# A change to a kernel

A Trainium2 kernel in raw Bass. Each change is traced through the code before it is run; then its result is given, and at the end why.

## The inputs

From the reference program:

~~~python
kernel_name = 'mk_dlrm_tower_d1_rec_r8_1eb9c9'
~~~

The reference program's inputs, by name, type and shape:

~~~text
dense_ctx: float32 [1024, 16]
ids: int32 [1024, 39]
tbl_0: float32 [125000, 16]
tbl_1: float32 [1000, 16]
tbl_2: float32 [1000, 16]
tbl_3: float32 [125000, 16]
tbl_4: float32 [1000, 16]
tbl_5: float32 [125000, 16]
tbl_6: float32 [12500, 16]
tbl_7: float32 [1250, 16]
tbl_8: float32 [1250, 16]
tbl_9: float32 [125000, 16]
tbl_10: float32 [1000, 16]
tbl_11: float32 [1000, 16]
tbl_12: float32 [12500, 16]
tbl_13: float32 [12500, 16]
tbl_14: float32 [12500, 16]
tbl_15: float32 [1000, 16]
tbl_16: float32 [1250, 16]
tbl_17: float32 [125000, 16]
tbl_18: float32 [1000, 16]
tbl_19: float32 [1000, 16]
tbl_20: float32 [125000, 16]
tbl_21: float32 [1000, 16]
tbl_22: float32 [125000, 16]
tbl_23: float32 [1000, 16]
tbl_24: float32 [125000, 16]
tbl_25: float32 [125000, 16]
tbl_26: float32 [12500, 16]
tbl_27: float32 [1000, 16]
tbl_28: float32 [1000, 16]
tbl_29: float32 [125000, 16]
tbl_30: float32 [1000, 16]
tbl_31: float32 [12500, 16]
tbl_32: float32 [1250, 16]
tbl_33: float32 [12500, 16]
tbl_34: float32 [125000, 16]
tbl_35: float32 [12500, 16]
tbl_36: float32 [12500, 16]
tbl_37: float32 [125000, 16]
tbl_38: float32 [125000, 16]
W_top1: float32 [272, 512]
b_top1: float32 [512]
W_top2: float32 [512, 256]
b_top2: float32 [256]
W_top3: float32 [256, 1]
L0_rec_w0: float32 [39, 39, 128]
L0_rec_w1: float32 [39, 64, 128]
L0_rec_w2: float32 [39, 64, 128]
L0_rec_b0: float32 [128]
L0_rec_b1: float32 [128]
L0_rec_b2: float32 [128]
~~~

## The kernel

This version passes the check below.

~~~python
import concourse.bass as bass
from concourse import mybir
FP32 = mybir.dt.float32
FP32R = mybir.dt.float32r
I32 = mybir.dt.int32
ALU = mybir.AluOpType
ACT = mybir.ActivationFunctionType
AX = mybir.AxisListType
B, F, D, S = 1024, 39, 16, 128
HALF = S // 2
CHUNK = 128
CHUNKS = B // CHUNK
QS = 4
SB = CHUNK // QS
N = SB * D
STEPS = CHUNKS * QS
SHIFTS = (F + 1) // 2
SLOTS = S // F
ROWS0 = SLOTS * F
TILES0 = -(-SHIFTS // SLOTS)
LAST0 = (SHIFTS - SLOTS * (TILES0 - 1)) * F
TILES = (F + 1) // 2
LASTT = (F - 2 * (TILES - 1)) * HALF
GT = 2
GROUPS = [(a, a + GT) for a in (*range(0, TILES - 2 * GT, GT), TILES - GT, TILES - 2 * GT)]
NG = len(GROUPS)
TAIL = NG - 2
SPLIT = {1: (0, 1, 2, 3, 6, TAIL), 2: (4, 5, 6, TAIL)}
TWICE = {1: (0, 2, 4, 6), 2: (2, 4, 6)}
POOL_GROUPS = [(0, 4), (4, TILES0)]
G_FIRST = NG
G_STEP = 2 * NG
K_FIRST = len(SPLIT[1])
K_STEP = K_FIRST + len(SPLIT[2])
GATHERS = (26, F)
PAIRS_CUT = 8
RELUS_AFTER = {1: 0, 0: 0, 2: 6}
SUM2_AT = 8
SUM01_AT = 6
RING = 8
HRING = 4
J1, J2, DENSE = 512, 256, 16
MN = 512
def rows_of(layer, tile):
    if layer == 0:
        return LAST0 if tile == TILES0 - 1 else ROWS0
    return LASTT if tile == TILES - 1 else S
def is_split(layer, t):
    if layer == 0:
        return False
    g = next(g for g, (a, b) in enumerate(GROUPS) if a <= t < b)
    return g in SPLIT[layer] and (g != TAIL or t == TILES - 1)
def tile_at(layer, t):
    before = [(l, x) for l in range(3) for x in range(TILES if l else TILES0)]
    before = before[:before.index((layer, t))]
    return sum(is_split(*x) == is_split(layer, t) for x in before)
def build(nc, dense, ids, tables, wa, wb, w1, w2, biases, wt1, bt1, wt2, bt2, wt3, ident, out):
    def sb(name, shape, dt=FP32):
        return nc.alloc_sbuf_tensor(name, shape, dt)
    sem = nc.alloc_semaphore
    x0_dram = nc.dram_tensor("x0_scratch", [STEPS, 2 * F, N], FP32).ap()
    ids_all = sb("ids_all", [CHUNK, CHUNKS, F], I32)
    ids_now = sb("ids_now", [CHUNK, F], I32)
    emb = sb("emb", [CHUNK, F * D])
    x0t = sb("x0t", [F, QS, D, SB])
    eye = sb("eye", [128, 128])
    x0_rep = sb("x0_rep", [ROWS0, N])
    x0_shift = sb("x0_shift", [ROWS0, TILES0, N])
    x0_pair = sb("x0_pair", [S, 2, TILES, N])
    direct01 = sb("direct01", [S, 2, N])
    direct2 = sb("direct2", [S, N])
    logit01 = sb("logit01", [S, B])
    logit2 = sb("logit2", [S, B])
    prod_ptr = nc.sbuf_base
    prod = sb("prod", [S, RING, GT, N])
    low = nc.alloc_sbuf_tensor_at("low", [S, RING, GT, N], FP32R, offset=prod_ptr)
    high = sb("high", [S, HRING, GT, N], FP32R)
    kinds = [is_split(l, t) for l in range(3) for t in range(TILES if l else TILES0)]
    n32, nsp = kinds.count(False), kinds.count(True)
    w_32 = sb("w_32", [S, n32, S])
    w_hi = sb("w_hi", [S, nsp, S], FP32R)
    w_lo = sb("w_lo", [S, nsp, S], FP32R)
    bias = sb("bias", [S, 3])
    bias_t1 = sb("bias_t1", [128, J1 // 128])
    bias_t2 = sb("bias_t2", [128, J2 // 128])
    w_t3 = sb("w_t3", [128, J2 // 128])
    stage = prod[:, :, :, :].rearrange("p r g n -> p (r g n)").rearrange("p (t s) -> p t s", s=S)
    STAGE = {0: 0, 1: 2 * TILES0, 2: 2 * TILES0 + TILES}
    even = x0_pair[:, 0, :, :].rearrange("p t n -> p (t n)")
    odd = x0_pair[:, 1, :, :].rearrange("p t n -> p (t n)")
    w_t1 = even[:, 0:3 * J1].rearrange("p (k j) -> p k j", k=3)
    w_t2 = even[:, 3 * J1:3 * J1 + 4 * J2].rearrange("p (k j) -> p k j", k=4)
    dense_t = even[0:DENSE, 3 * J1 + 4 * J2:3 * J1 + 4 * J2 + B]
    y_row = even[0:1, 3 * J1 + 4 * J2 + B:3 * J1 + 4 * J2 + 2 * B]
    dense_in = even[:, 3 * J1 + 4 * J2 + 2 * B:3 * J1 + 4 * J2 + 2 * B + CHUNKS * DENSE].rearrange(
        "p (c f) -> p c f", f=DENSE)
    h1 = odd[:, 0:4 * B].rearrange("p (m b) -> p m b", m=4)
    h2 = odd[:, 4 * B:6 * B].rearrange("p (m b) -> p m b", m=2)
    z_ps = {l: nc.alloc_psum_tensor(f"z{l}_ps", [S, N], FP32) for l in range(3)}
    tr_ps = [nc.alloc_psum_tensor(f"tr{i}_ps", [S, N], FP32) for i in range(2)]
    x_dup = {l: nc.alloc_psum_tensor(f"x{l}_dup", [S, N], FP32) for l in (1, 2)}
    mlp_ps = list(z_ps.values())
    MR = len(mlp_ps)
    s_ids, s_idsc, s_eye, s_dense = sem("ids_loaded"), sem("ids_copied"), sem("eye_loaded"), sem("dense_loaded")
    s_w, s_bias, s_wz = sem("weights_loaded"), sem("biases_loaded"), sem("weights_zeroed")
    s_xz = sem("x0_pads_zeroed")
    s_ws, s_wp = sem("weights_summed"), sem("weights_ready")
    s_emb = sem("emb_gathered")
    s_tr, s_trc, s_scr = sem("transposed"), sem("transposes_copied"), sem("x0_stored")
    s_shift = sem("shifts_loaded")
    s_pair = [[sem(f"pairs_loaded_{p}_{part}") for part in "ab"] for p in ("even", "odd")]
    s_prod0, s_used0 = sem("layer0_products_ready"), sem("layer0_products_used")
    s_prod, s_used = sem("products_ready"), sem("products_used")
    s_hi, s_lo = sem("high_ready"), sem("low_ready")
    s_z = {l: sem(f"z{l}_ready") for l in range(3)}
    s_x = {1: sem("x1_ready"), 2: sem("x2_ready")}
    s_d = {l: sem(f"direct{l}_ready") for l in range(3)}
    s_sum01, s_sum2 = sem("direct01_summed"), sem("direct2_summed")
    s_wt = sem("mlp_weights_loaded")
    s_dtr, s_dtc = sem("dense_transposed"), sem("dense_copied")
    s_m, s_mr = sem("mlp_product_ready"), sem("mlp_relu_done")
    s_out = sem("y_stored")
    s_pe_note, s_pool_note = sem("transposes_begun"), sem("gathers_begun")
    def layers_of(c, q):
        if c is None:
            return (0, 1)
        return (2,) if q == QS - 1 and isinstance(c, int) and c == CHUNKS - 1 else (0, 2, 1)
    def start_of(c, q, layer):
        if c is None:
            return 0, 0
        g, k = G_FIRST + G_STEP * q + G_STEP * QS * c, K_FIRST + K_STEP * q + K_STEP * QS * c
        return (g, k) if layer in (0, 2) else (g + NG, k + len(SPLIT[2]))
    def step_of(c, q, layer):
        return 0 if c is None else QS * c + (q + (0 if layer == 2 else 1))
    def parity_of(c, q, layer):
        return 0 if c is None else (q + (0 if layer == 2 else 1)) % 2
    def slot_of(c, q, layer):
        last = isinstance(c, int) and c == CHUNKS - 1 and layers_of(c, q) == (2,)
        if c is None or last:
            return start_of(c, q, layer)
        return start_of(0, q, layer)
    block = nc.Block()
    with block:
        @block.sync
        def _(sp):
            sp.dma_start(ids_all[:, :, :], ids.rearrange("(c p) f -> p c f", p=CHUNK)).then_inc(s_ids, 16)
            sp.dma_start(eye[:, :], ident).then_inc(s_eye, 16)
            sp.wait_ge(s_wz, 1)
            full = ROWS0 * (TILES0 - 1)
            sp.dma_start(stage[0:ROWS0, 0:TILES0 - 1, :],
                         wa[0:full, :].rearrange("(t p) s -> p t s", p=ROWS0)).then_inc(s_w, 16)
            sp.dma_start(stage[0:LAST0, TILES0 - 1, :], wa[full:full + LAST0, :]).then_inc(s_w, 16)
            sp.dma_start(stage[F:ROWS0, TILES0, :], wb[F:ROWS0, :]).then_inc(s_w, 16)
            sp.dma_start(stage[0:ROWS0, TILES0 + 1:2 * TILES0 - 1, :],
                         wb[ROWS0:full, :].rearrange("(t p) s -> p t s", p=ROWS0)).then_inc(s_w, 16)
            sp.dma_start(stage[0:LAST0, 2 * TILES0 - 1, :], wb[full:full + LAST0, :]).then_inc(s_w, 16)
            for l, w in ((1, w1), (2, w2)):
                flat = w.rearrange("h k s -> (h k) s")
                n = S * (TILES - 1)
                sp.dma_start(stage[:, STAGE[l]:STAGE[l] + TILES - 1, :],
                             flat[0:n, :].rearrange("(t p) s -> p t s", p=S)).then_inc(s_w, 16)
                sp.dma_start(stage[0:LASTT, STAGE[l] + TILES - 1, :], flat[n:n + LASTT, :]).then_inc(s_w, 16)
            def row(i, r):
                return x0_dram[i, r, :]
            def load_shifts(i):
                for j in range(SLOTS):
                    tiles = len(range(j, SHIFTS, SLOTS))
                    at = row(i, j)
                    sp.dma_start(x0_shift[j * F:(j + 1) * F, 0:tiles, :],
                                 bass.AP(at.tensor, at.offset, [[N, F], [SLOTS * N, tiles], [1, N]])).then_inc(s_shift, 16)
                    sp.dma_start(x0_rep[j * F:(j + 1) * F, :], x0_dram[i, 0:F, :]).then_inc(s_shift, 16)
            def load_pairs(i, parity):
                for part, (t0, t1) in enumerate(((0, PAIRS_CUT), (PAIRS_CUT, TILES))):
                    for j in range(2):
                        tiles = len(range(2 * t0 + j, min(2 * t1, F), 2))
                        at = row(i, 2 * t0 + j)
                        sp.dma_start(x0_pair[j * HALF:(j + 1) * HALF, parity, t0:t0 + tiles, :],
                                     bass.AP(at.tensor, at.offset, [[0, HALF], [2 * N, tiles], [1, N]])
                                     ).then_inc(s_pair[parity][part], 16)
            def chunk(c):
                sp.wait_ge(s_scr, 32 * (c + 1))
                for q in range(QS):
                    i = QS * c + q
                    if not (isinstance(c, int) and i == 0):
                        sp.wait_ge(s_used0, i)
                    load_shifts(i)
                    if not (isinstance(c, int) and i < 2):
                        sp.wait_ge(s_prod, G_STEP * i + (G_FIRST + NG - 2 * G_STEP))
                    load_pairs(i, q % 2)
            sp.wait_ge(s_xz, 1)
            chunk(0)
            with sp.Fori(1, CHUNKS) as c:
                chunk(c)
            sp.wait_ge(s_prod, start_of(CHUNKS - 1, QS - 2, 1)[0])
            sp.dma_start(dense_in, dense.rearrange("(c p) f -> p c f", p=CHUNK)).then_inc(s_dense, 16)
            sp.dma_start(w_t1[:, 0:2, :], wt1[0:2 * S, :].rearrange("(k p) j -> p k j", p=S)).then_inc(s_wt, 16)
            sp.dma_start(w_t1[0:DENSE, 2, :], wt1[2 * S:2 * S + DENSE, :]).then_inc(s_wt, 16)
            sp.dma_start(w_t2, wt2.rearrange("(k p) j -> p k j", p=128)).then_inc(s_wt, 16)
            sp.wait_ge(s_mr, 2 * 4 + 2 * 2 + 2)
            sp.dma_start(out.rearrange("b o -> o b"), y_row[:, :]).then_inc(s_out, 16)
            sp.wait_ge(s_out, 16)
        @block.gpsimd
        def _(pool):
            pool.wait_ge(s_ids, 16)
            def indices(c):
                nc.gpsimd.tensor_copy(ids_now[:, :], ids_all[:, c, :]).then_inc(s_idsc, 1)
                pool.wait_ge(s_idsc, c + 1)
                pool.sem_inc(s_pool_note, 1)
            def gather(f0, f1):
                for f in range(f0, f1):
                    pool.indirect_dma_start(emb[:, f * D:(f + 1) * D], None, tables[f][:, :],
                                            bass.IndirectOffsetOnAxis(ap=ids_now[:, f:f + 1], axis=0)).then_inc(s_emb, 16)
            def store(c):
                pool.wait_ge(s_trc, QS * (c + 1))
                for half in range(2):
                    dst = x0_dram[bass.ds(QS * c, QS), half * F:(half + 1) * F, :]
                    pool.dma_start(dst.rearrange("q f n -> f q n"),
                                   x0t[:, :, :, :].rearrange("f q d b -> f q (d b)")).then_inc(s_scr, 16)
            def products0(step):
                pool.wait_ge(s_shift, 2 * SLOTS * 16 * (step + 1))
                for a, b in POOL_GROUPS:
                    nc.gpsimd.tensor_tensor(x0_shift[:, a:b, :], x0_shift[:, a:b, :],
                                            x0_rep[:, :].unsqueeze(1).to_broadcast([ROWS0, b - a, N]),
                                            ALU.mult).then_inc(s_prod0, 1)
            indices(0)
            gather(0, F)
            store(0)
            products0(0)
            with pool.Fori(0, CHUNKS - 1) as c:
                products0(QS * c + 1)
                pool.wait_ge(s_tr, QS * (c + 1))
                pool.wait_ge(s_emb, 16 * F * (c + 1))
                indices(c + 1)
                gather(0, GATHERS[0])
                products0(QS * c + 2)
                gather(GATHERS[0], GATHERS[1])
                products0(QS * c + 3)
                store(c + 1)
                products0(QS * c + 4)
            for q in range(1, QS):
                products0(QS * (CHUNKS - 1) + q)
        @block.tensor
        def _(pe):
            def transposes(c):
                pe.wait_ge(s_emb, 16 * F * (c + 1))
                rows = emb[:, :].rearrange("b (f d) -> b d f", d=D)
                for r in range(4):
                    if not (isinstance(c, int) and c == 0 and r < 2):
                        pe.wait_ge(s_trc, 4 * c + r - 1)
                    pe.sem_inc(s_pe_note, 1)
                    for d in range(4):
                        last = nc.tensor.transpose(tr_ps[r % 2][0:F, d * CHUNK:(d + 1) * CHUNK],
                                                   rows[:, 4 * r + d, :], eye[:, :])
                    last.then_inc(s_tr, 1)
            def layer(l, c, q, step):
                g0, k0 = start_of(c, q, l)
                sg, sk = slot_of(c, q, l)
                if not (isinstance(step, int) and step == 0):
                    pe.wait_ge(s_d[l], step)
                if l == 0:
                    for g, (a, b) in enumerate(POOL_GROUPS):
                        pe.wait_ge(s_prod0, len(POOL_GROUPS) * step + g + 1)
                        for t in range(a, b):
                            n = rows_of(l, t)
                            last = nc.tensor.matmul(z_ps[l][:, :], w_32[0:n, tile_at(l, t), :], x0_shift[0:n, t, :],
                                                    start=(t == 0), stop=(t == TILES0 - 1))
                    last.then_inc(s_used0, 1)
                    return
                k = 0
                left = sum((3 if rows_of(l, t) > HALF else 2) if is_split(l, t) else 1
                           for t in range(TILES))
                first = [True]
                def product(w, p):
                    nonlocal left
                    left -= 1
                    last = nc.tensor.matmul(z_ps[l][:, :], w, p, start=first[0], stop=(left == 0))
                    first[0] = False
                    return last
                for g, (a, b) in enumerate(GROUPS):
                    slot = (sg + g) % RING
                    if g in SPLIT[l]:
                        hslot = (sk + k) % HRING
                        if g == TAIL:
                            pe.wait_ge(s_prod, g0 + g + 1)
                            for t in range(a, b - 1):
                                product(w_32[0:rows_of(l, t), tile_at(l, t), :], prod[0:rows_of(l, t), slot, t - a, :])
                            at = tile_at(l, b - 1)
                            pe.wait_ge(s_hi, k0 + k + 1)
                            product(w_lo[0:LASTT, at, :], high[0:LASTT, hslot, 0, :])
                            pe.wait_ge(s_lo, k0 + k + 1)
                            last = product(w_hi[:, at, :], high[:, hslot, 0, :])
                        else:
                            pe.wait_ge(s_hi, k0 + k + 1)
                            for t in range(a, b):
                                n, at = rows_of(l, t), tile_at(l, t)
                                product(w_hi[0:n, at, :], high[0:n, hslot, t - a, :])
                                product(w_lo[0:n, at, :], high[0:n, hslot, t - a, :])
                            pe.wait_ge(s_lo, k0 + k + 1)
                            for t in range(a, b):
                                n, at = rows_of(l, t), tile_at(l, t)
                                last = product(w_hi[0:n, at, :], low[0:n, slot, t - a, :])
                        k += 1
                    else:
                        pe.wait_ge(s_prod, g0 + g + 1)
                        for t in range(a, b):
                            n, at = rows_of(l, t), tile_at(l, t)
                            last = product(w_32[0:n, at, :], prod[0:n, slot, t - a, :])
                    last.then_inc(s_used, 1)
            pe.wait_ge(s_eye, 16)
            transposes(0)
            pe.wait_ge(s_wp, 1)
            layer(0, None, 0, 0)
            layer(1, None, 0, 0)
            def body(c, q):
                for l in layers_of(c, q):
                    layer(l, c, q, step_of(c, q, l))
                    if l == 0 and q == 1 and not (isinstance(c, int) and c == CHUNKS - 1):
                        transposes(c + 1)
            with pe.Fori(0, CHUNKS - 1) as c:
                for q in range(QS):
                    body(c, q)
            for q in range(QS):
                body(CHUNKS - 1, q)
            pe.wait_ge(s_dense, 16)
            for r in range(2):
                for j in range(4):
                    last = nc.tensor.transpose(tr_ps[r][0:DENSE, j * CHUNK:(j + 1) * CHUNK],
                                               dense_in[:, 4 * r + j, :], eye[:, :])
                last.then_inc(s_dtr, 1)
            pe.wait_ge(s_wt, 48)
            pe.wait_ge(s_d[2], STEPS)
            pe.wait_ge(s_dtc, 2)
            pe.wait_ge(s_sum01, STEPS + 2)
            pe.wait_ge(s_sum2, STEPS)
            n = 0
            for nb in range(B // MN):
                cols = slice(nb * MN, (nb + 1) * MN)
                for m in range(J1 // 128):
                    if n >= MR:
                        pe.wait_ge(s_mr, n - MR + 1)
                    ps = mlp_ps[n % MR]
                    js = slice(m * 128, (m + 1) * 128)
                    nc.tensor.matmul(ps[:, :], w_t1[:, 0, js], logit01[:, cols], start=True, stop=False)
                    nc.tensor.matmul(ps[:, :], w_t1[:, 1, js], logit2[:, cols], start=False, stop=False)
                    nc.tensor.matmul(ps[:, :], w_t1[0:DENSE, 2, js], dense_t[:, cols],
                                     start=False, stop=True).then_inc(s_m, 1)
                    n += 1
            for nb in range(B // MN):
                cols = slice(nb * MN, (nb + 1) * MN)
                pe.wait_ge(s_mr, 4 * (nb + 1))
                for m in range(J2 // 128):
                    pe.wait_ge(s_mr, n - MR + 1)
                    js = slice(m * 128, (m + 1) * 128)
                    for k in range(4):
                        last = nc.tensor.matmul(mlp_ps[n % MR][:, :], w_t2[:, k, js], h1[:, k, cols],
                                                start=(k == 0), stop=(k == 3))
                    last.then_inc(s_m, 1)
                    n += 1
            for nb in range(B // MN):
                cols = slice(nb * MN, (nb + 1) * MN)
                pe.wait_ge(s_mr, 8 + 2 * (nb + 1))
                pe.wait_ge(s_mr, n - MR + 1)
                for k in range(2):
                    last = nc.tensor.matmul(mlp_ps[n % MR][0:1, :], w_t3[:, k:k + 1], h2[:, k, cols],
                                            start=(k == 0), stop=(k == 1))
                last.then_inc(s_m, 1)
                n += 1
        @block.scalar
        def _(act):
            with nc.allow_non_contiguous_dma("one column of biases"):
                for l in range(3):
                    act.dma_start(bias[:, l:l + 1], biases[l].unsqueeze(1)).then_inc(s_bias, 16)
                act.dma_start(bias_t1[:, :], bt1.rearrange("(m p) -> p m", p=128)).then_inc(s_bias, 16)
                act.dma_start(bias_t2[:, :], bt2.rearrange("(m p) -> p m", p=128)).then_inc(s_bias, 16)
                act.dma_start(w_t3[:, :], wt3.rearrange("(m p) o -> p (m o)", p=128)).then_inc(s_bias, 16)
            def copy_transposes(c):
                if not (isinstance(c, int) and c == 0):
                    act.wait_ge(s_scr, 32 * c)
                for r in range(4):
                    act.wait_ge(s_tr, 4 * c + r + 1)
                    nc.scalar.copy(x0t[:, :, 4 * r:4 * r + 4, :],
                                   tr_ps[r % 2][0:F, :].rearrange("f (d q b) -> f q d b", d=4, q=QS)).then_inc(s_trc, 1)
            def round_high(l, g, c, q):
                g0, k0 = start_of(c, q, l)
                sg, sk = slot_of(c, q, l)
                k = SPLIT[l].index(g)
                a, b = GROUPS[g]
                n = S
                act.wait_ge(s_prod, g0 + g + 1)
                if not (c is None and sk + k < HRING):
                    act.wait_ge(s_used, g0 + g - groups_back(c, q, l, g, HRING) + 1)
                if g == TAIL:
                    nc.scalar.copy(high[0:LASTT, (sk + k) % HRING, 0, :],
                                   prod[0:LASTT, (sg + g) % RING, b - 1 - a, :]).then_inc(s_hi, 1)
                else:
                    nc.scalar.copy(high[0:n, (sk + k) % HRING, 0:b - a, :],
                                   prod[0:n, (sg + g) % RING, 0:b - a, :]).then_inc(s_hi, 1)
            def groups_back(c, q, l, g, back):
                order = [(y, x) for y in (() if c is None else (2, 1)) + layers_of(c, q) if y for x in range(NG)]
                here = at = max(n for n, x in enumerate(order) if x == (l, g))
                while back:
                    at -= 1
                    back -= order[at][1] in SPLIT[order[at][0]]
                return here - at
            def relus(l, groups, step, parity):
                if l == 0:
                    act.wait_ge(s_used0, step + 1)
                else:
                    act.wait_ge(s_used, groups)
                first = isinstance(step, int) and step == 0
                if l < 2:
                    if not first:
                        act.wait_ge(s_prod, G_STEP * step + (G_FIRST - G_STEP + (0 if l == 0 else NG)))
                    nc.scalar.activation(x_dup[l + 1][0:HALF, :], z_ps[l][0:HALF, :], ACT.Relu, bias=bias[0:HALF, l:l + 1])
                    nc.scalar.activation(x_dup[l + 1][HALF:S, :], z_ps[l][0:HALF, :], ACT.Relu,
                                         bias=bias[0:HALF, l:l + 1]).then_inc(s_x[l + 1], 1)
                    act.wait_ge(s_sum01, step + 1)
                    nc.scalar.activation(direct01[l * HALF:(l + 1) * HALF, parity, :], z_ps[l][HALF:S, :], ACT.Relu,
                                         bias=bias[HALF:S, l:l + 1]).then_inc(s_d[l], 1)
                else:
                    if not first:
                        act.wait_ge(s_sum2, step)
                    nc.scalar.activation(direct2[:, :], z_ps[l][:, :], ACT.Relu, bias=bias[:, l:l + 1]).then_inc(s_d[l], 1)
            def flow(layers, c, q, before):
                for l in layers:
                    for g in range(NG if l else 0):
                        if before and g == RELUS_AFTER[before[0]]:
                            relus(*before)
                            if before[0] == 0 and q == 1 and not (isinstance(c, int) and c == CHUNKS - 1):
                                copy_transposes(c + 1)
                            before = None
                        if g in SPLIT[l]:
                            round_high(l, g, c, q)
                    if before:
                        relus(*before)
                    before = (l, start_of(c, q, l)[0] + NG, step_of(c, q, l), parity_of(c, q, l))
            act.wait_ge(s_bias, 96)
            copy_transposes(0)
            flow((0, 1), None, 0, None)
            def body(c, q):
                flow(layers_of(c, q), c, q, (1, start_of(c, q, layers_of(c, q)[0])[0], QS * c + q, q % 2))
            with act.Fori(0, CHUNKS - 1) as c:
                for q in range(QS):
                    body(c, q)
            for q in range(QS):
                body(CHUNKS - 1, q)
            relus(2, start_of(CHUNKS - 1, QS - 1, 2)[0] + NG, STEPS - 1, (STEPS - 1) % 2)
            act.wait_ge(s_prod, start_of(CHUNKS - 1, QS - 2, 1)[0])
            for r in range(2):
                act.wait_ge(s_dtr, r + 1)
                nc.scalar.copy(dense_t[:, r * MN:(r + 1) * MN], tr_ps[r][0:DENSE, :]).then_inc(s_dtc, 1)
            n = 0
            for dst, b_col, m_tiles in ((h1, bias_t1, 4), (h2, bias_t2, 2)):
                for nb in range(B // MN):
                    for m in range(m_tiles):
                        act.wait_ge(s_m, n + 1)
                        nc.scalar.activation(dst[:, m, nb * MN:(nb + 1) * MN], mlp_ps[n % MR][:, :], ACT.Relu,
                                             bias=b_col[:, m:m + 1]).then_inc(s_mr, 1)
                        n += 1
            for nb in range(B // MN):
                act.wait_ge(s_m, n + 1)
                nc.scalar.copy(y_row[:, nb * MN:(nb + 1) * MN], mlp_ps[n % MR][0:1, :]).then_inc(s_mr, 1)
                n += 1
        @block.vector
        def _(dve):
            for t in (TILES0 - 1, TILES0, 2 * TILES0 - 1, STAGE[1] + TILES - 1):
                nc.vector.memset(stage[:, t, :], 0.0)
            nc.vector.memset(stage[:, STAGE[2] + TILES - 1, :], 0.0).then_inc(s_wz, 1)
            nc.vector.memset(x0_shift[:, TILES0 - 1, :], 0.0).then_inc(s_sum01, 2)
            nc.vector.memset(x0_pair[HALF:S, :, TILES - 1, :], 0.0).then_inc(s_xz, 1)
            dve.wait_ge(s_w, 9 * 16)
            nc.vector.tensor_tensor(stage[0:ROWS0, 0:TILES0, :], stage[0:ROWS0, 0:TILES0, :],
                                    stage[0:ROWS0, TILES0:2 * TILES0, :], ALU.add).then_inc(s_ws, 1)
            dve.wait_ge(s_ws, 1)
            def weights_of(split):
                for l in range(3):
                    n = ROWS0 if l == 0 else S
                    for t in range(TILES if l else TILES0):
                        if is_split(l, t) == split:
                            yield stage[0:n, STAGE[l] + t, :], (slice(0, n), tile_at(l, t))
            for raw, at in weights_of(False):
                nc.vector.tensor_copy(w_32[at], raw)
            for raw, at in weights_of(True):
                last = nc.vector.tensor_copy(w_hi[at], raw)
            last.then_inc(s_ws, 1)
            dve.wait_ge(s_ws, 2)
            for raw, at in weights_of(True):
                last = nc.vector.tensor_tensor(w_lo[at], raw, w_hi[at].bitcast(FP32), ALU.subtract)
            last.then_inc(s_ws, 1)
            dve.wait_ge(s_ws, 3)
            for l in (1, 2):
                at = tile_at(l, TILES - 1)
                last = nc.vector.tensor_copy(w_hi[HALF:S, at, :], w_hi[0:HALF, at, :])
            last.then_inc(s_wp, 1)
            dve.wait_ge(s_wp, 1)
            ring = prod[:, :, :, :].rearrange("p r g n -> p (r g) n")
            def products(l, g, groups, c, q, step, parity):
                g0, _ = start_of(c, q, l)
                sg, _ = slot_of(c, q, l)
                a, b = GROUPS[g][0], GROUPS[g + groups - 1][1]
                if not (c is None and g + groups <= RING):
                    dve.wait_ge(s_used, g0 + g + groups - RING)
                slot = (sg + g) % RING
                if g == 0:
                    dve.wait_ge(s_x[l], step + 1)
                for part, first_tile in enumerate((0, PAIRS_CUT)):
                    if l == 1 and a == first_tile:
                        dve.wait_ge(s_pair[parity][part], 16 * (step + 2 - parity))
                nc.vector.tensor_tensor(ring[:, slot * GT:slot * GT + b - a, :], x0_pair[:, parity, a:b, :],
                                        x_dup[l][:, :].unsqueeze(1).to_broadcast([S, b - a, N]),
                                        ALU.mult).then_inc(s_prod, groups)
            def low_parts(l, g, c, q):
                _, k0 = start_of(c, q, l)
                sg, sk = slot_of(c, q, l)
                k = SPLIT[l].index(g)
                a, b = GROUPS[g]
                n = S
                slot = (sg + g) % RING
                dve.wait_ge(s_hi, k0 + k + 1)
                if g == TAIL:
                    hs = (sk + k) % HRING
                    nc.vector.tensor_tensor(high[HALF:S, hs, 0, :], prod[0:LASTT, slot, b - 1 - a, :],
                                            high[0:LASTT, hs, 0, :].bitcast(FP32), ALU.subtract).then_inc(s_lo, 1)
                    return
                nc.vector.tensor_tensor(low[0:n, slot, 0:b - a, :], prod[0:n, slot, 0:b - a, :],
                                        high[0:n, (sk + k) % HRING, 0:b - a, :].bitcast(FP32), ALU.subtract).then_inc(s_lo, 1)
            def sum_direct(src, dst, step, ready, count):
                dve.wait_ge(ready, step + 1)
                nc.vector.tensor_reduce(dst[:, bass.ds(SB * step, SB)], src.rearrange("p (d b) -> p b d", d=D),
                                        AX.X, ALU.add).then_inc(count, 1)
            def flow(layers, c, q):
                due = []
                for l in layers:
                    if l == 0:
                        continue
                    step, parity = step_of(c, q, l), parity_of(c, q, l)
                    g = 0
                    while g < NG:
                        groups = 2 if g in TWICE[l] else 1
                        products(l, g, groups, c, q, step, parity)
                        for at in due:
                            low_parts(*at, c, q)
                        due = [(l, x) for x in range(g, g + groups) if x in SPLIT[l]]
                        g += groups
                        if l == 2 and g == SUM01_AT:
                            sum_direct(direct01[:, parity, :], logit01, step, s_d[1], s_sum01)
                        if l == 1 and g == SUM2_AT and c is not None:
                            sum_direct(direct2[:, :], logit2, step - 1, s_d[2], s_sum2)
            flow((0, 1), None, 0)
            def body(c, q):
                flow(layers_of(c, q), c, q)
            with dve.Fori(0, CHUNKS - 1) as c:
                for q in range(QS):
                    body(c, q)
            for q in range(QS):
                body(CHUNKS - 1, q)
            sum_direct(direct2[:, :], logit2, STEPS - 1, s_d[2], s_sum2)
def kernel(dense_ctx, ids, W_top1, b_top1, W_top2, b_top2, W_top3,
           L0_rec_w0, L0_rec_w1, L0_rec_w2, L0_rec_b0, L0_rec_b1, L0_rec_b2, **tables):
    import numpy as np
    import concourse.bacc as bacc
    from concourse.bass_utils import run_bass_kernel_spmd
    nc = bacc.Bacc("TRN2", target_bir_lowering=False, num_devices=1)
    arrays = {}
    def given(name, a):
        arrays[name] = np.ascontiguousarray(a)
        return nc.dram_tensor(name, arrays[name].shape, mybir.dt.from_np(arrays[name].dtype), kind="ExternalInput").ap()
    h = np.tile(np.arange(F), SHIFTS)
    k = (h + np.repeat(np.arange(SHIFTS), F)) % F
    w0 = np.asarray(L0_rec_w0)
    args = [given("dense_ctx", dense_ctx), given("ids", ids), [given(f"tbl_{f}", tables[f"tbl_{f}"]) for f in range(F)],
            given("w0_hk", w0[h, k]), given("w0_kh", w0[k, h]), given("w1", L0_rec_w1), given("w2", L0_rec_w2),
            [given("b0", L0_rec_b0), given("b1", L0_rec_b1), given("b2", L0_rec_b2)],
            given("w_top1", W_top1), given("b_top1", b_top1), given("w_top2", W_top2), given("b_top2", b_top2),
            given("w_top3", W_top3), given("identity", np.eye(128, dtype=np.float32))]
    out = nc.dram_tensor("y", (B, 1), FP32, kind="ExternalOutput").ap()
    build(nc, *args, out)
    r = run_bass_kernel_spmd(nc, [arrays], core_ids=[0])
    return r.results[0]["y"]
~~~

## The check

Each version is built for the chip and then run in the instruction-level simulator with its race detector on. The run must end, and the outputs must be finite and agree with the reference within bounds. A version can fail by a data race, a semaphore race, a deadlock, NaN or inf, wrong values, a read of memory that it has not written, or a refusal by the build. The simulator fills memory that was never written with NaN and refuses most reads of bytes that still belong to an earlier tile.

## Change 1, to the kernel above

~~~diff
--- before.py
+++ after.py
@@ -28,13 +28,15 @@
 SPLIT = {1: (0, 1, 2, 3, 6, TAIL), 2: (4, 5, 6, TAIL)}
 TWICE = {1: (0, 2, 4, 6), 2: (2, 4, 6)}
 POOL_GROUPS = [(0, 4), (4, TILES0)]
-G_FIRST = NG
+G_FIRST = 2 * NG
 G_STEP = 2 * NG
-K_FIRST = len(SPLIT[1])
+K_FIRST = 2 * len(SPLIT[1])
 K_STEP = K_FIRST + len(SPLIT[2])
-GATHERS = (26, F)
-PAIRS_CUT = 8
-RELUS_AFTER = {1: 0, 0: 0, 2: 6}
+GATHERS = 20
+PAIRS = (0, 6, 12, TILES)
+RELU0_AFTER = 5
+RELU2_AFTER = 6
+TR_AT = 1
 SUM2_AT = 8
 SUM01_AT = 6
 RING = 8
@@ -108,7 +110,7 @@
     s_emb = sem("emb_gathered")
     s_tr, s_trc, s_scr = sem("transposed"), sem("transposes_copied"), sem("x0_stored")
     s_shift = sem("shifts_loaded")
-    s_pair = [[sem(f"pairs_loaded_{p}_{part}") for part in "ab"] for p in ("even", "odd")]
+    s_pair = [[sem(f"pairs_loaded_{p}_{part}") for part in range(len(PAIRS) - 1)] for p in ("even", "odd")]
     s_prod0, s_used0 = sem("layer0_products_ready"), sem("layer0_products_used")
     s_prod, s_used = sem("products_ready"), sem("products_used")
     s_hi, s_lo = sem("high_ready"), sem("low_ready")
@@ -124,21 +126,18 @@
     def layers_of(c, q):
         if c is None:
             return (0, 1)
-        return (2,) if q == QS - 1 and isinstance(c, int) and c == CHUNKS - 1 else (0, 2, 1)
+        return (2,) if q >= QS - 2 and isinstance(c, int) and c == CHUNKS - 1 else (0, 2, 1)
     def start_of(c, q, layer):
         if c is None:
-            return 0, 0
+            return NG * q, len(SPLIT[1]) * q
         g, k = G_FIRST + G_STEP * q + G_STEP * QS * c, K_FIRST + K_STEP * q + K_STEP * QS * c
+        if isinstance(c, int) and c == CHUNKS - 1 and q == QS - 1:
+            return g - NG, k - len(SPLIT[1])
         return (g, k) if layer in (0, 2) else (g + NG, k + len(SPLIT[2]))
     def step_of(c, q, layer):
-        return 0 if c is None else QS * c + (q + (0 if layer == 2 else 1))
-    def parity_of(c, q, layer):
-        return 0 if c is None else (q + (0 if layer == 2 else 1)) % 2
+        return q if c is None else QS * c + (q + (0 if layer == 2 else 2))
     def slot_of(c, q, layer):
-        last = isinstance(c, int) and c == CHUNKS - 1 and layers_of(c, q) == (2,)
-        if c is None or last:
-            return start_of(c, q, layer)
-        return start_of(0, q, layer)
+        return start_of(c if c is None or layers_of(c, q) == (2,) else 0, q, layer)
     block = nc.Block()
     with block:
         @block.sync
@@ -170,7 +169,9 @@
                                  bass.AP(at.tensor, at.offset, [[N, F], [SLOTS * N, tiles], [1, N]])).then_inc(s_shift, 16)
                     sp.dma_start(x0_rep[j * F:(j + 1) * F, :], x0_dram[i, 0:F, :]).then_inc(s_shift, 16)
             def load_pairs(i, parity):
-                for part, (t0, t1) in enumerate(((0, PAIRS_CUT), (PAIRS_CUT, TILES))):
+                for part, (t0, t1) in enumerate(zip(PAIRS, PAIRS[1:])):
+                    if not (isinstance(i, int) and i < 2):
+                        sp.wait_ge(s_prod, G_STEP * i + (G_FIRST - 2 * G_STEP + (NG if t1 == TILES else t1 // GT)))
                     for j in range(2):
                         tiles = len(range(2 * t0 + j, min(2 * t1, F), 2))
                         at = row(i, 2 * t0 + j)
@@ -184,14 +185,12 @@
                     if not (isinstance(c, int) and i == 0):
                         sp.wait_ge(s_used0, i)
                     load_shifts(i)
-                    if not (isinstance(c, int) and i < 2):
-                        sp.wait_ge(s_prod, G_STEP * i + (G_FIRST + NG - 2 * G_STEP))
                     load_pairs(i, q % 2)
             sp.wait_ge(s_xz, 1)
             chunk(0)
             with sp.Fori(1, CHUNKS) as c:
                 chunk(c)
-            sp.wait_ge(s_prod, start_of(CHUNKS - 1, QS - 2, 1)[0])
+            sp.wait_ge(s_prod, start_of(CHUNKS - 1, QS - 2, 2)[0] + NG)
             sp.dma_start(dense_in, dense.rearrange("(c p) f -> p c f", p=CHUNK)).then_inc(s_dense, 16)
             sp.dma_start(w_t1[:, 0:2, :], wt1[0:2 * S, :].rearrange("(k p) j -> p k j", p=S)).then_inc(s_wt, 16)
             sp.dma_start(w_t1[0:DENSE, 2, :], wt1[2 * S:2 * S + DENSE, :]).then_inc(s_wt, 16)
@@ -226,18 +225,19 @@
             gather(0, F)
             store(0)
             products0(0)
+            products0(1)
             with pool.Fori(0, CHUNKS - 1) as c:
-                products0(QS * c + 1)
                 pool.wait_ge(s_tr, QS * (c + 1))
                 pool.wait_ge(s_emb, 16 * F * (c + 1))
                 indices(c + 1)
-                gather(0, GATHERS[0])
+                gather(0, GATHERS)
                 products0(QS * c + 2)
-                gather(GATHERS[0], GATHERS[1])
+                gather(GATHERS, F)
                 products0(QS * c + 3)
                 store(c + 1)
                 products0(QS * c + 4)
-            for q in range(1, QS):
+                products0(QS * c + 5)
+            for q in range(2, QS):
                 products0(QS * (CHUNKS - 1) + q)
         @block.tensor
         def _(pe):
@@ -309,12 +309,13 @@
             pe.wait_ge(s_eye, 16)
             transposes(0)
             pe.wait_ge(s_wp, 1)
-            layer(0, None, 0, 0)
-            layer(1, None, 0, 0)
+            for step in range(2):
+                layer(0, None, step, step)
+                layer(1, None, step, step)
             def body(c, q):
                 for l in layers_of(c, q):
                     layer(l, c, q, step_of(c, q, l))
-                    if l == 0 and q == 1 and not (isinstance(c, int) and c == CHUNKS - 1):
+                    if l == 0 and q == TR_AT and not (isinstance(c, int) and c == CHUNKS - 1):
                         transposes(c + 1)
             with pe.Fori(0, CHUNKS - 1) as c:
                 for q in range(QS):
@@ -396,13 +397,15 @@
                     nc.scalar.copy(high[0:n, (sk + k) % HRING, 0:b - a, :],
                                    prod[0:n, (sg + g) % RING, 0:b - a, :]).then_inc(s_hi, 1)
             def groups_back(c, q, l, g, back):
-                order = [(y, x) for y in (() if c is None else (2, 1)) + layers_of(c, q) if y for x in range(NG)]
+                before = (1,) * q if c is None else (1, 2) if q == QS - 1 and layers_of(c, q) == (2,) else (1,)
+                order = [(y, x) for y in before + layers_of(c, q) if y for x in range(NG)]
                 here = at = max(n for n, x in enumerate(order) if x == (l, g))
                 while back:
                     at -= 1
                     back -= order[at][1] in SPLIT[order[at][0]]
+                assert at >= 0
                 return here - at
-            def relus(l, groups, step, parity):
+            def relus(l, step, parity, groups=None):
                 if l == 0:
                     act.wait_ge(s_used0, step + 1)
                 else:
@@ -410,7 +413,8 @@
                 first = isinstance(step, int) and step == 0
                 if l < 2:
                     if not first:
-                        act.wait_ge(s_prod, G_STEP * step + (G_FIRST - G_STEP + (0 if l == 0 else NG)))
+                        act.wait_ge(s_prod, NG if l == 0 and isinstance(step, int) and step == 1
+                                    else G_STEP * step + (G_FIRST + (-2 * G_STEP if l == 0 else NG - G_STEP)))
                     nc.scalar.activation(x_dup[l + 1][0:HALF, :], z_ps[l][0:HALF, :], ACT.Relu, bias=bias[0:HALF, l:l + 1])
                     nc.scalar.activation(x_dup[l + 1][HALF:S, :], z_ps[l][0:HALF, :], ACT.Relu,
                                          bias=bias[0:HALF, l:l + 1]).then_inc(s_x[l + 1], 1)
@@ -421,31 +425,40 @@
                     if not first:
                         act.wait_ge(s_sum2, step)
                     nc.scalar.activation(direct2[:, :], z_ps[l][:, :], ACT.Relu, bias=bias[:, l:l + 1]).then_inc(s_d[l], 1)
-            def flow(layers, c, q, before):
-                for l in layers:
-                    for g in range(NG if l else 0):
-                        if before and g == RELUS_AFTER[before[0]]:
-                            relus(*before)
-                            if before[0] == 0 and q == 1 and not (isinstance(c, int) and c == CHUNKS - 1):
-                                copy_transposes(c + 1)
-                            before = None
-                        if g in SPLIT[l]:
-                            round_high(l, g, c, q)
-                    if before:
-                        relus(*before)
-                    before = (l, start_of(c, q, l)[0] + NG, step_of(c, q, l), parity_of(c, q, l))
             act.wait_ge(s_bias, 96)
             copy_transposes(0)
-            flow((0, 1), None, 0, None)
+            relus(0, 0, 0)
+            for g in SPLIT[1]:
+                round_high(1, g, None, 0)
+            relus(1, 0, 0, NG)
+            relus(0, 1, 1)
+            for g in SPLIT[1]:
+                round_high(1, g, None, 1)
             def body(c, q):
-                flow(layers_of(c, q), c, q, (1, start_of(c, q, layers_of(c, q)[0])[0], QS * c + q, q % 2))
+                start = start_of(c, q, 2)[0]
+                layers = layers_of(c, q)
+                for g in range(NG):
+                    if g == RELU0_AFTER and 0 in layers:
+                        relus(0, QS * c + (q + 2), q % 2)
+                        if q == TR_AT and not (isinstance(c, int) and c == CHUNKS - 1):
+                            copy_transposes(c + 1)
+                    if g in SPLIT[2]:
+                        round_high(2, g, c, q)
+                if 1 in layers or q == QS - 2:
+                    relus(1, QS * c + (q + 1), (q + 1) % 2, start)
+                for g in range(NG if 1 in layers else 0):
+                    if g == RELU2_AFTER:
+                        relus(2, QS * c + q, q % 2, start + NG)
+                    if g in SPLIT[1]:
+                        round_high(1, g, c, q)
+                if 1 not in layers:
+                    relus(2, QS * c + q, q % 2, start + NG)
             with act.Fori(0, CHUNKS - 1) as c:
                 for q in range(QS):
                     body(c, q)
             for q in range(QS):
                 body(CHUNKS - 1, q)
-            relus(2, start_of(CHUNKS - 1, QS - 1, 2)[0] + NG, STEPS - 1, (STEPS - 1) % 2)
-            act.wait_ge(s_prod, start_of(CHUNKS - 1, QS - 2, 1)[0])
+            act.wait_ge(s_prod, start_of(CHUNKS - 1, QS - 2, 2)[0] + NG)
             for r in range(2):
                 act.wait_ge(s_dtr, r + 1)
                 nc.scalar.copy(dense_t[:, r * MN:(r + 1) * MN], tr_ps[r][0:DENSE, :]).then_inc(s_dtc, 1)
@@ -498,12 +511,12 @@
                 g0, _ = start_of(c, q, l)
                 sg, _ = slot_of(c, q, l)
                 a, b = GROUPS[g][0], GROUPS[g + groups - 1][1]
-                if not (c is None and g + groups <= RING):
+                if not (c is None and g0 + g + groups <= RING):
                     dve.wait_ge(s_used, g0 + g + groups - RING)
                 slot = (sg + g) % RING
                 if g == 0:
                     dve.wait_ge(s_x[l], step + 1)
-                for part, first_tile in enumerate((0, PAIRS_CUT)):
+                for part, first_tile in enumerate(PAIRS[:-1]):
                     if l == 1 and a == first_tile:
                         dve.wait_ge(s_pair[parity][part], 16 * (step + 2 - parity))
                 nc.vector.tensor_tensor(ring[:, slot * GT:slot * GT + b - a, :], x0_pair[:, parity, a:b, :],
@@ -533,7 +546,7 @@
                 for l in layers:
                     if l == 0:
                         continue
-                    step, parity = step_of(c, q, l), parity_of(c, q, l)
+                    step, parity = step_of(c, q, l), q % 2
                     g = 0
                     while g < NG:
                         groups = 2 if g in TWICE[l] else 1
@@ -545,8 +558,11 @@
                         if l == 2 and g == SUM01_AT:
                             sum_direct(direct01[:, parity, :], logit01, step, s_d[1], s_sum01)
                         if l == 1 and g == SUM2_AT and c is not None:
-                            sum_direct(direct2[:, :], logit2, step - 1, s_d[2], s_sum2)
+                            sum_direct(direct2[:, :], logit2, step - 2, s_d[2], s_sum2)
+                if layers == (2,):
+                    sum_direct(direct2[:, :], logit2, step, s_d[2], s_sum2)
             flow((0, 1), None, 0)
+            flow((0, 1), None, 1)
             def body(c, q):
                 flow(layers_of(c, q), c, q)
             with dve.Fori(0, CHUNKS - 1) as c:
@@ -554,7 +570,6 @@
                     body(c, q)
             for q in range(QS):
                 body(CHUNKS - 1, q)
-            sum_direct(direct2[:, :], logit2, STEPS - 1, s_d[2], s_sum2)
 def kernel(dense_ctx, ids, W_top1, b_top1, W_top2, b_top2, W_top3,
            L0_rec_w0, L0_rec_w1, L0_rec_w2, L0_rec_b0, L0_rec_b1, L0_rec_b2, **tables):
     import numpy as np
~~~

### Trace

1. The diff in order.
- Constants: `G_FIRST` 10 to 20 and `K_FIRST` 6 to 12, with `G_STEP` and the text of `K_STEP` kept; `GATHERS = 20`; `PAIRS = (0, 6, 12, TILES)` replaces `PAIRS_CUT`; `RELU0_AFTER`, `RELU2_AFTER` and `TR_AT` replace `RELUS_AFTER`.
- `s_pair`: three semaphores per parity.
- `layers_of`, `start_of`, `step_of`, `slot_of`: layers 0 and 1 run two steps ahead of layer 2; the last two bodies hold layer 2 only.
- SP: a wait per part in `load_pairs`; another threshold before `dense_in`.
- Pool: `products0(1)` moves to the prologue, `products0` up to `QS*c + 5`.
- PE: a prologue of two steps.
- ACT: `groups_back`, `relus` and the flow are rewritten.
- DVE: the `s_used` guard, the pair waits over `PAIRS[:-1]`, parity, and the placing of `sum_direct`.

2. Numbers. F=39 gives TILES=20. `GROUPS` is (0,2), (2,4) ... (14,16), (18,20), (16,18), so NG=10 and TAIL=8. `SPLIT[1]` has 6 entries and `SPLIT[2]` has 4. N=512, so each z tensor fills one 2 KiB bank. TILES0=7, SLOTS=3.

3. Product counts. Prologue groups are 0..9 and 10..19. Body c=0,q=0 has layer 2 at 20..29 and layer 1 at 30..39. Body q=1 starts at 40. With `G_STEP`=20 this agrees. At the end, c=7: q=2 starts at 20+40+560=620 and holds only layer 2, so q=3 must start at 630; 640-10=630. This closes.

4. Does reloading the pairs overwrite tiles still being read? For i=2 the waits are 20*2+20-40+3=23, then 26, then 30. Layer 2 of step 0 reads tiles 0..5 in products 20..22, tiles 6..11 in 23..25, and the rest by 29. Layer 1 of step 0 came earlier on DVE. The producer side closes.

5. Does the consumer wait for each part? The lines are `for part, first_tile in enumerate(PAIRS[:-1])` with `if l == 1 and a == first_tile`. The values of `first_tile` are 0, 6, 12. `TWICE[1]` is (0, 2, 4, 6), so layer 1 makes product calls at g=0, 2, 4, 6, 8, 9, covering tiles 0:4, 4:8, 8:12, 12:16, 18:20, 16:18. The values of `a` are 0, 4, 8, 12, 18, 16. The value 6 never occurs. Part 0 is awaited at a=0 and part 2 at a=12, while `s_pair[parity][1]` is awaited nowhere. The old cut, 8, was a call's start.

6. Could something else order the part 1 load, tiles 6..11, before the call at a=4 reads tiles 4..7? In prologue step 0 DVE holds `s_pair[0][0]` >= 32 and `s_x[1]` >= 1. That x comes from ACT after `s_used0` >= 1, from PE after `s_prod0`, from Pool after `s_shift` >= 96. Those 96 come from the six DMAs of `load_shifts(0)`, issued before any pair load. None carries part 1. The Trainium skill's DMA page says that DMAs on one queue are not ordered in completion and that only the full semaphore count shows the data has landed. The part 2 wait comes after both the a=4 and a=8 reads, so it could not help them anyway. SP writes `x0_pair[:, 0, 6:12, :]` and DVE reads tiles 6 and 7 of it unordered. The finding holds on the first step and again on every later one.

7. Could the bytes be protected otherwise? The only earlier writer of `x0_pair` is the memset of tile 19's upper half. If part 1 were late, DVE would read unwritten bytes; the long Pool and PE work of step 0 probably lets it land, but that is timing only.

8. High counts. `K_STEP = K_FIRST + len(SPLIT[2])` now yields 12+4=16, while each body makes 4+6=10 high groups. Prologue: 0..11. q=0: layer 2 at k0=12, layer 1 at 16, ending with a real count of 22. For q=1, k0=12+16=28. Does it wait for something that never comes? DVE issues products 0, 1, (2,3), (4,5), (6,7), then `low_parts` for g=4 waits for `s_hi` >= 29. ACT takes s_hi from 22 to 25 with groups 4, 5 and 6, then needs the TAIL product, which DVE has not issued. PE also waits for 29. The engines stand still: a certain hang in body c=0, q=1.

9. Does the wrong `sk` cause an earlier conflict in `high`? q=1 starts at slot 28%4=0 instead of 2. Slot 0 last held layer 1's g=6; the product of group 4 waits for `s_used` >= g0+4+2-8, i.e. g0-2, which covers g=6. Slot 1 held TAIL; before g=5 ACT runs `relus(0, 3)`, which waits for `s_used0` >= 4, and PE issues that layer after TAIL, with matmuls completing in program order. No earlier race arises here.

10. ACT relus. `relus(0, 1)` waits for `s_prod` >= 10, the last readers of x1 of step 0. `relus(0, 2)` waits for 40+20-40=20, all layer 1 products of step 1. `relus(1, 1)` waits for 20+20+10-20=30, layer 2 of step 0. These close. `direct01` at parity 0 for step 2 waits for `s_sum01` >= 3: two from the memset, one from step 0's sum. That closes too.

11. Pool. `products0(1)` waits for `s_shift` >= 192, and SP reloads only after `s_used0` >= 1, which PE reaches in its prologue. No new cycle. `x0_rep` and `x0_shift` keep their protection.

12. Weighing. Two faults stand: the unawaited part 1 of the pair loads, in the very first layer 1 products, and the stop at body q=1 from the stretched `K_STEP`. The first lies in the prologue and is unordered on every schedule, so a detector working on ordering should meet it before the hang. A data race is forecast, with the deadlock as the alternative if the run's stop is reported first.

Verdict before the run: it fails with a data race (chance of passing: 2 in 100).

### Result

The version failed with a data race.

~~~text
RaceCondition: Single-core race (core 0)
READ(x0_pair) without proper synchronization with prior op WRITE(x0_pair) that updates pairs_loaded_even_1 to 16, but this READ only waited on pairs_loaded_even_1 >= 0. The prior op is SDMA packets on HWDGE queue of SP (qSPDynamicHW) engines 0,1,2,3,4,5,6,7,8,9,10,11,12,13,14,15 (#17 on engine 0).
Prior Instruction I-75 :  SP DMACopy out=[dt.float32@x0_pair_set+3072:[[20480, 64], [512, 6], [1, 512]]] in=[dt.float32@x0_scratch_set+6144:[[0, 64], [1024, 6], [1, 512]]] queue=qSPDynamicHW mode=Copy oob_is_err=True cce_op=AluOpType.bypass single_packet=False ant_dge_precooked=False  update:S[pairs_loaded_even_1]+=16
Current Instruction I-2653 : DVE TensorTensor out=[dt.float32@prod_set+2048:[[8192, 128], [1, 2048]]] in=[dt.float32@x0_pair_set+2048:[[20480, 128], [1, 2048]], dt.float32@x1_dup_set:[[512, 128], [0, 4], [1, 512]]] op=AluOpType.mult  update:S[products_ready]+=2
~~~

## Trying a fix

Step 5 found this fault: `pairs_loaded_even_1`, "only waited on >= 0", is its unawaited part 1. I-75 writes tiles 6 to 11; I-2653, at byte 2048, is the call over tiles 4 to 7. The stretched `K_STEP` of step 8 is mended alongside.

~~~diff
--- before.py
+++ after.py
@@ -32,5 +32,5 @@
 G_STEP = 2 * NG
 K_FIRST = 2 * len(SPLIT[1])
-K_STEP = K_FIRST + len(SPLIT[2])
+K_STEP = len(SPLIT[1]) + len(SPLIT[2])
 GATHERS = 20
 PAIRS = (0, 6, 12, TILES)
@@ -518,5 +518,5 @@
                     dve.wait_ge(s_x[l], step + 1)
                 for part, first_tile in enumerate(PAIRS[:-1]):
-                    if l == 1 and a == first_tile:
+                    if l == 1 and a <= first_tile < b:
                         dve.wait_ge(s_pair[parity][part], 16 * (step + 2 - parity))
                 nc.vector.tensor_tensor(ring[:, slot * GT:slot * GT + b - a, :], x0_pair[:, parity, a:b, :],
~~~

Layer 1 now awaits parts 0, 1 and 2 in its calls over tiles 0:4, 4:8 and 12:16, before any read of them. With `K_STEP` 10, body q=1 starts at 22, and the last two bodies at 312 and 316, as counted. No wait of the part 1 load needs a later product, so no cycle appears. The main risk is a fault in the rewritten ACT flow, hidden until now by the early stop. Chance of passing: 90 in 100.

The patched version passed the check.

The run confirms that the patched version passes; it was not run on a chip. The part 1 wait cures the race, and nothing of the change is given up. Neither hunk was tested alone, so the stop that `K_STEP` would have caused rests on step 8's count. One reading in the cause is false: "at byte 2048". The offset counts fp32 elements, 4*512, which is byte 8192.

## Why change 1 failed

The deciding rule comes from the DMA page of the Trainium skill: only the full completion count shows that a DMA's data has landed. Before the change the cut, 8, was the start of a layer 1 call, so the equality test fired for both parts.

A chip has the same gap: in step 2 the load may issue at `s_prod` 26 while layer 1 reads those tiles in groups 33 to 35, so stale data is possible there; how often was not measured.

The trace in hindsight. The verdict before the run was right about the data race. Step 5 decided it by listing the call starts against the cuts, and step 6 by showing that no indirect chain carries part 1.

Recounts hold: reload thresholds 23, 26 and 30, last product starts 620 and 630, `s_shift` 96.

The stop of step 8 was never run by itself. Its arithmetic stands: with `K_STEP` 16, body q=1 waits for `s_hi` 29 while ACT can reach only 25.

To carry over. When a load is cut into parts with a semaphore each, list the tile range of every consumer call and check that each part's full count is awaited, by the consumer or through a chain of other waits, before the first call that overlaps it, and not only where a call starts on the cut. When a constant such as `K_FIRST` changes, recompute every constant derived from it.
